# A change to a kernel

A Trainium2 kernel in raw Bass for eight cores. Each change is traced through the code before it is run; then its result is given, and at the end why.

## The inputs

From the reference program:

~~~python
kernel_name = 'mk_sandwich_d1_jaxref_r2_8ec3d5'
~~~

The reference program's inputs, by name, type and shape, before any split over the cores:

~~~text
L0_attn_input_seq: float32 [8, 1024, 512]
L0_attn_w: float32 [512, 2048]
L0_attn_u: float32 [512, 2048]
L0_attn_bias: float32 [2048]
L0_ffn_w_freq_real: float32 [512, 512]
L0_ffn_w_freq_imag: float32 [512, 512]
L0_ffn_bias: float32 [512]
~~~

## The kernel

This version passes the check below. Parts that the changes do not touch are left out, as marked.

~~~python
from contextlib import ExitStack
import concourse.bass as bass
from concourse import mybir
P = 128
F32 = mybir.dt.float32
F32R = mybir.dt.float32r
ALU = mybir.AluOpType
ACT = mybir.ActivationFunctionType
CORES = 8
EPS = 1e-5
C, I, F, O = range(4)
COLUMN_OF_GATE = {I: 0, F: 1, O: 2, C: 3}
def at_least(eng, sem, value):
    if value > 0:
        eng.wait_ge(sem, value)
def basis_columns(D):
    half = D // 2
# ... lines 18 to 24 stand in the diff
    HALF = D // 2
    assert B == P and D == H == 512 and KC == 4
    SPANS, STARTS = basis_columns(D)
# ... lines 28 to 37 left out
    def read_before(t, g):
        if t == 0 or (t, g) == (1, C):
            return None
        return (C, 1) if (t, g) == (1, F) else (g, t - 1 if g == F else t)
    def seed_count(t, g):
        assert t > 0
# ... lines 44 to 68 stand in the diff
        SPREAD_BANK = {C: F, I: I, O: O, F: H_BANK}
        M_BANKS = (X_BANK, X2_BANK, Y_BANK, H_BANK)
# ... lines 71 to 77 stand in the diff
        x_st, h_st, x1_st, y_st = (statistics(n) for n in ("x", "h", "x1", "y"))
        minus_shift = sb("minus_shift", [P, 1])
# ... lines 80 to 82 left out
        X_RING, X2_RING, Y_RING = 5, 3, 2
# ... lines 84 to 87 left out
        gate_c = sb("gate_c", [P, H])
        gate_f = sb("gate_f", [P, H])
        m_sin = gate_f
        m_tmp = [gate_io, gate_c]
        c_state = sb("c_state", [P, H])
        h_tile = sb("h_tile", [P, H])
        blank_hi = left_lo[1]
# ... lines 95 to 101 stand in the diff
        x2_lo = [sb(f"x2_lo{i}", [P, KC, P], F32R) for i in range(X2_RING)]
# ... lines 103 to 153 stand in the diff
            if (kind, t) == ("x", 2):
                return gate_c
            return {"x": gate_f, "h": gate_io, "x2": xn2}[kind]
        landing = {"x": xn, "h": gate_c, "x2": x2}
        def turns_before(kind, t):
            return len([s for s in range(t) if (kind, s) in turned_by_dma])
        x_ring = [x_tile[:, i] for i in range(X_RING - 1)] + [x_late[:]]
        x_at = [x_ring[t % X_RING] for t in range(T)]
# ... lines 162 to 177 stand in the diff
        ident_zeroed = sem("ident_zeroed")
        ident_ready = sem("ident_ready")
# ... lines 180 to 188 stand in the diff
        cols_folded = sem("cols_folded")
        f_hi_ready = sem("f_hi_ready")
        f_lo_ready = sem("f_lo_ready")
# ... lines 192 to 194 left out
        m_done = sem("m_done")
# ... lines 196 to 203 left out
        blocks_written = {kind: sem(f"blocks_written_{kind}") for kind in tile_of}
# ... lines 205 to 208 left out
        x_turned = sem("x_turned")
        x_hi_ready = sem("x_hi_ready")
        x_lo_ready = sem("x_lo_ready")
        x_done = sem("x_done")
        banks_opened = sem("banks_opened")
        seeded = {bank: sem(f"seeded{bank}") for bank in (C, I, F, O)}
        gate_done = sem("gate_done")
        gate_read = {g: sem(f"gate_read{g}") for g in (C, I, F, O)}
        ic_ready = sem("ic_ready")
        fc_ready = sem("fc_ready")
# ... lines 219 to 224 stand in the diff
        x1_ready = sem("x1_ready")
        xn2_ready = sem("xn2_ready")
        x2_folded = sem("x2_folded")
        x2_turned = sem("x2_turned")
# ... lines 229 to 239 left out
        out_ready = {engine: sem(f"out_ready_{engine}") for engine in ("dve", "pool")}
        out_last_ready = sem("out_last_ready")
        block = ctx.enter_context(nc.Block())
        HALVES = (slice(0, HALF), slice(HALF, D))
        LATE_BANKS = (Y_BANK, H_BANK, C, I)
        def y_banks(t):
# ... lines 246 to 278 stand in the diff
            return "dve" if t == T - 4 else "pool"
        @block.sync
        def _(sp):
            def load_x(t):
                if t >= X_RING:
                    sp.wait_ge(out_ready["pool"], t - X_RING + 1)
                sp.dma_start(x_at[t], x[t]).then_inc(x_loaded[t], 16)
            def write_blocks(kind, t):
                if (kind, t) in turned_by_dma:
                    sp.wait_ge(blocks_ready[kind], turns_before(kind, t) + 1)
                    sp.dma_start(blocks_of[kind, t], blocks_in(kind, t)[:]).then_inc(blocks_written[kind], 16)
            def read_blocks(kind, t):
                if (kind, t) in turned_by_dma:
                    sp.wait_ge(blocks_written[kind], 16 * (turns_before(kind, t) + 1))
                    source = blocks_of[kind, t].rearrange("(i c) (p e) -> p c i e", i=NB, p=NB)
# ... lines 294 to 330 stand in the diff
                sp.dma_start(out[t], y_at[t]).then_inc(out_stored[t], 16)
                if t + X_RING < T:
# ... lines 333 to 354 stand in the diff
                write_blocks("h", t)
                read_blocks("h", t)
                write_blocks("x", t + 2)
# ... lines 358 to 368 left out
        def _(pe):
            def turn(bank, tile, turned):
                for k in range(KC):
                    mm = pe.transpose(psum[:, bank, k * P:(k + 1) * P], tile[:, k * P:(k + 1) * P], ident[:])
                mm.then_inc(turned, 1)
            def turn_first_x():
                pe.wait_ge(xn_ready, 1)
                for bank, half, turned in zip((X_BANK, X2_BANK), HALVES, (first_half_turned, x_turned)):
                    for k in range(KC // 2):
                        mm = pe.transpose(psum[:, bank, k * P:(k + 1) * P], xn[:, half][:, k * P:(k + 1) * P], ident[:])
                    mm.then_inc(turned, 1)
# ... lines 380 to 383 left out
            def turn_x2(t):
                pe.wait_ge(x2_folded, 3 * (t + 1))
                if t == 0:
# ... lines 387 to 399 stand in the diff
                load, bank = ("w", g), psum[:, bank_of(t, g), :]
                first_use = t == (1 if g == F else 0)
                hi, lo = (side[0 if t == 0 else 1] for side in (left_hi, left_lo))
                if t == 0:
                    pe.wait_ge(bias_ready, SPREAD_ORDER.index(g) + 1)
# ... lines 405 to 415 left out
                for k in range(KC):
                    if first_use:
                        wait_split(load, k)
                    mm = add_to(bank, hi[:, k, :], w_lo[g][:, k, :], last=t == 0 and k == KC - 1)
                mm.then_inc(x_done, 1)
            def first_x_part():
                load, bank = ("w", C), psum[:, bank_of(0, C), :]
                hi, lo = left_hi[0], left_lo[0]
                pe.wait_ge(bias_ready, SPREAD_ORDER.index(C) + 1)
                pe.wait_ge(first_half_hi_ready, 1)
                for k in range(KC):
                    if k == KC // 2:
# ... lines 428 to 434 stand in the diff
                for k in range(KC):
# ... lines 436 to 445 stand in the diff
                pe.wait_ge(h_hi_ready, t)
# ... lines 447 to 450 left out
                pe.wait_ge(h_lo_ready, t)
                for k in range(KC):
                    add_to(bank, lo[:, k, :], u_hi[g][:, k, :])
                for k in range(KC):
                    if t == 1:
                        wait_split(load, k)
                    mm = add_to(bank, hi[:, k, :], u_lo[g][:, k, :], last=k == KC - 1)
# ... lines 458 to 480 left out
            def feed_forward(t):
                hi, lo = x2_hi_at[t], x2_lo_at[t]
# ... lines 483 to 485 left out
                for n, (bank_index, columns) in enumerate(y_banks(t)):
# ... lines 487 to 492 left out
                    for k in range(KC):
                        mm = add_to(bank, lo[:, k, :], m_hi[:, k, columns], last=k == KC - 1)
                    mm.then_inc(y_done, 1)
# ... lines 496 to 527 stand in the diff
                for j in pair:
# ... lines 529 to 531 left out
            for pair in (G_ORDER[:2], G_ORDER[2:]):
                for d in pair:
                    m_chunks(d, (OPENING, 0))
                for d in pair:
                    m_chunks(d, (1, KC - 1)).then_inc(m_done, 1)
# ... lines 537 to 559 left out
        def wait_turned(eng, kind, t):
# ... lines 561 to 567 stand in the diff
                return (operand[:].rearrange("c k (i r) -> c k i r", i=NB),
# ... lines 569 to 575 stand in the diff
            hi_view, _ = operand_views(hi, kind, t)
            return lo_view, turned_view, hi_view.bitcast(F32)
# ... lines 578 to 587 stand in the diff
            def first_x_hi():
                operand, turned = operand_views(left_hi[0], "x", 0)
                act.wait_ge(first_half_turned, 1)
                act.copy(operand[:, 0], turned[:, 0]).then_inc(first_half_hi_ready, 1)
                act.wait_ge(x_turned, 1)
                act.copy(operand[:, 1], turned[:, 1]).then_inc(x_hi_ready, 1)
            def x_hi(t):
                wait_turned(act, "x", t)
                if t >= 2:
                    act.wait_ge(x_done, x_count(t - 1, O))
                act.copy(*operand_views(left_hi[1], "x", t)).then_inc(x_hi_ready, 1)
            def h_hi(t):
                wait_turned(act, "h", t)
                if t == 0:
                    act.wait_ge(x_done, x_count(0, O))
                else:
                    act.wait_ge(gate_done, h_count(t, O))
                act.copy(*operand_views(left_hi[0], "h", t)).then_inc(h_hi_ready, 1)
# ... lines 606 to 635 left out
            def keep_bias(g):
                act.wait_ge(bias_spread, SPREAD_ORDER.index(g) + 1)
                act.copy(bias_all[:, g, :], psum[:, SPREAD_BANK[g], :]).then_inc(bias_ready, 1)
# ... lines 639 to 657 left out
            def f_hi_part(n):
                act.wait_ge(cols_folded, 3 * (n + 1))
                act.copy(f_hi[:, CHUNK_ORDER[n], :], f_tmp[n % 2][:]).then_inc(f_hi_ready, 1)
# ... lines 661 to 671 left out
            def y_norm(t):
                act.wait_ge(y_offset_ready, 2 * (t + 1))
                if Y_RING <= t < T - LATE:
                    act.wait_ge(out_stored[t - Y_RING], 16)
# ... lines 676 to 682 left out
            def x2_hi_part(t):
                wait_turned(act, "x2", t)
# ... lines 685 to 727 stand in the diff
                    weight_hi(("u", F), n - 1)
# ... lines 729 to 736 stand in the diff
            for t in range(1, T):
# ... lines 738 to 777 left out
        def _(dve):
# ... lines 779 to 789 left out
            def x_stats(t):
                dve.wait_ge(x_loaded[t], 16)
                stats(x_st, t, x_at[t], x_stat)
            def turn_blocks(kind, t):
                if (kind, t) in turned_by_dma:
                    if kind == "x":
                        dve.wait_ge(xn_ready, t + 1)
                        if t == 2:
                            dve.wait_ge(h_lo_ready, 1)
                        else:
                            dve.wait_ge(c_ready, t - 1)
                    if kind == "h":
                        dve.wait_ge(h_ready, t + 1)
                    if kind == "x2":
                        dve.wait_ge(x2_folded, 3 * (t + 1))
                    dve.transpose(blocks_in(kind, t)[:], tile_of[kind][:].rearrange("b (k p c) -> b p k c", k=KC, p=NB)
                                  ).then_inc(blocks_ready[kind], 1)
            def wait_tile_free(kind, t, turned, lo_ready):
                if t > 0 and (kind, t - 1) in turned_by_dma:
                    if landing[kind] is tile_of[kind]:
                        dve.wait_ge(lo_ready, t)
                    else:
                        dve.wait_ge(blocks_ready[kind], turns_before(kind, t))
                elif t > 0:
                    dve.wait_ge(turned, t)
            def x_norm(t):
                wait_tile_free("x", t, x_turned, x_lo_ready)
# ... lines 817 to 823 left out
            def h_lo(t):
# ... lines 825 to 834 stand in the diff
                if t == 0:
                    dve.tensor_mul(c_state[:], gate_io[:], gate_c[:]).then_inc(c_ready, 1)
                else:
                    dve.tensor_mul(gate_io[:], gate_io[:], gate_c[:]).then_inc(ic_ready, 1)
            def cell_fc(t):
                dve.wait_ge(gate_read[F], t)
# ... lines 841 to 845 left out
                dve.tensor_add(c_state[:], gate_f[:], gate_io[:]).then_inc(c_ready, 1)
# ... lines 847 to 853 stand in the diff
                dve.wait_ge(h_ready, t + 1)
                stats(h_st, t, h_tile[:], h_stat)
# ... lines 856 to 863 left out
            def x2_part(t):
                x2_norm(t)
# ... lines 866 to 872 stand in the diff
            def x2_fold(t):
                dve.wait_ge(xn2_ready, t + 1)
                wait_tile_free("x2", t, x2_turned, x2_lo_ready)
                dve.tensor_copy(x2[:, 0:D:HALF], xn2[:, 0:D:HALF]).then_inc(x2_folded, 1)
                dve.tensor_add(x2[:, 1:HALF], xn2[:, 1:HALF], xn2[:, D - 1:HALF:-1]).then_inc(x2_folded, 1)
                dve.tensor_sub(x2[:, HALF + 1:D], xn2[:, 1:HALF], xn2[:, D - 1:HALF:-1]).then_inc(x2_folded, 1)
            def x2_lo_part(t):
                dve.wait_ge(x2_hi_ready, t + 1)
                dve.tensor_sub(*lo_views(x2_lo_at[t], x2_hi_at[t], "x2", t)).then_inc(x2_lo_ready, 1)
# ... lines 882 to 908 left out
            def y_last_norm():
# ... lines 910 to 919 left out
                for half in HALVES:
# ... lines 921 to 932 stand in the diff
            def col_fold(n):
                r = n // 2
                if n % 2 == 0:
                    dve.wait_ge(rows_summed, r + 1)
                else:
                    dve.wait_ge(rows_differed, 2 * (r + 1))
# ... lines 939 to 942 left out
                dve.tensor_copy(f[:, 0:D:HALF], even[:, 0:D:HALF]).then_inc(cols_folded, 1)
                dve.tensor_add(f[:, 1:HALF], even[:, 1:HALF], even[:, D - 1:HALF:-1]).then_inc(cols_folded, 1)
                dve.tensor_sub(f[:, HALF + 1:D], odd[:, D - 1:HALF:-1], odd[:, 1:HALF]).then_inc(cols_folded, 1)
            def f_lo_part(n):
# ... lines 947 to 956 stand in the diff
                                         in1=g_hi[:, j, :].bitcast(F32), op0=ALU.mult, op1=ALU.subtract
                                         ).then_inc(g_lo_ready, 1)
            def m_unfold(n):
                bank, m = psum[:, M_BANKS[G_ORDER[n]], :], m_tmp[n % 2]
                dve.wait_ge(m_done, n + 1)
# ... lines 962 to 968 stand in the diff
            def m_lo_part(n):
                d = G_ORDER[n]
# ... lines 971 to 1021 stand in the diff
                last = t == T - 1
# ... lines 1023 to 1084 left out
        def _(pool):
            def rstd(kind, t, stat, ready, steps=3):
                _, _, ve, r = kind
# ... lines 1088 to 1095 left out
                                   ).then_inc(h_shift_ready, 1)
            def rstd_x1(t):
# ... lines 1098 to 1122 stand in the diff
            pool.memset(minus_half[:], -0.5).then_inc(minus_half_ready, 1)
            pool.memset(ident[:], 0.0).then_inc(ident_zeroed, 1)
# ... lines 1125 to 1145 stand in the diff
                if 2 < t <= T - LATE:
# ... lines 1147 to 1162 left out
def _fourier_basis(n):
    import numpy as np
    half = n // 2
    index = np.outer(np.arange(n), np.arange(n))
    full = np.zeros((n, n))
# ... lines 1168 to 1174 stand in the diff
    def mirrored(a):
        return np.concatenate([np.zeros_like(a[:1]), a[:half:-1]])
    parts = np.stack([real[:half], mirrored(real), imag[:half], mirrored(imag)], axis=1)
    return np.ascontiguousarray(parts.reshape(half // P, P, 4, real.shape[1]))
def kernel(**inputs):
    import numpy as np
    import concourse.bacc as bacc
    from concourse.bass_utils import run_bass_kernel_spmd
# ... lines 1183 to 1201 stand in the diff
                 for kind in ("x", "h", "x2") for t in range(x.shape[0])})
    args.append(nc.dram_tensor("out", in_maps[0]["x"].shape, F32, kind="ExternalOutput").ap())
    build(nc, *args)
    results = run_bass_kernel_spmd(nc, in_maps, core_ids=list(range(CORES))).results
    return np.concatenate([r["out"] for r in results], axis=1)
~~~

## The check

Each version is built for the chip and then run in the instruction-level simulator with its race detector on. The run must end, and the outputs must be finite and agree with the reference within bounds. A version can fail by a data race, a semaphore race, a deadlock, NaN or inf, wrong values, a read of memory that it has not written, or a refusal by the build. The simulator fills memory that was never written with NaN and refuses most reads of bytes that still belong to an earlier tile. The race detector takes semaphore waits and drains, with what follows from them, as order. Queue order serves between TensorE's matmuls and transposes, except in the row-tile case below; on another engine it does not order a compute instruction's write after an earlier compute instruction's read, whatever the distance. It also counts as data races, when nothing orders them, two engines on one PSUM bank and 32-partition quadrant, reads included; two matmuls from different row tiles of one tiling mode into one bank and quadrant; and two Pool instructions in which different Q7 cores both read or both write the same 16 partitions, the cores being counted from each operand's start partition. A wait on an engine's compute instruction covers its earlier compute instructions. Most reads of SBUF or PSUM bytes last written under another tensor's name are refused, padding included.

## Change 1, to the kernel above

~~~diff
--- before.py
+++ after.py
@@ -18,7 +18,7 @@
     spans = [(0, half + 2)] * (half // P) + [(0, D)] + [(half, D)] * (half // P - 1)
     starts = [sum(b - a for a, b in spans[:r]) for r in range(len(spans) + 1)]
     return spans, starts
-def build(nc, x, w, u, gate_bias, spectrum, spectrum_edge, basis, ffn_bias, blocks_of, out):
+def build(nc, x, w, u, gate_bias, spectrum, spectrum_edge, basis_hi, basis_lo, ffn_bias, blocks_of, out):
     T, B, D = x.shape
     H = u.shape[0]
     KC = D // P
@@ -44,25 +44,24 @@
         return t
     W_GATES = [C, I, O, F]
     U_GATES = [C, I, F, O]
-    LOADS = [("w", C), ("w", I), ("w", O), ("spectrum", 0), ("w", F), "basis", ("spectrum", 1)]
-    LOADS += [("u", g) for g in U_GATES]
-    SLOTS = 3
     WEIGHTS = [("w", g) for g in W_GATES] + [("u", g) for g in U_GATES]
     def pieces(load):
         if load == WEIGHTS[0]:
-            return [(slice(k, k + 1), "pool" if k == KC - 2 else "dve") for k in range(KC)]
-        return [(slice(0, 2), "pool"), (slice(2, 4), "dve")]
-    def split_count(load, piece, engine=None):
-        before = [p for l in WEIGHTS[:WEIGHTS.index(load)] for p in pieces(l)] + pieces(load)[:piece + 1]
-        return len([p for p in before if engine in (None, p[1])])
-    def last_split(load, engine):
-        return split_count(load, len(pieces(load)) - 1, engine)
+            return [slice(k, k + 1) for k in range(KC)]
+        return [slice(0, 2), slice(2, 4)]
+    def split_count(load, piece):
+        return sum(len(pieces(l)) for l in WEIGHTS[:WEIGHTS.index(load)]) + piece + 1
+    ALL_SPLIT = split_count(WEIGHTS[-1], len(pieces(WEIGHTS[-1])) - 1)
     LATE = 5
     with ExitStack() as ctx:
         def sb(name, shape, dt=F32, where=ctx):
             return where.enter_context(nc.sbuf_tensor(name, shape, dt))
         def sem(name):
             return ctx.enter_context(nc.semaphore(name))
+        def raw_and_rounded(name, shape, where=ctx):
+            with ExitStack() as loading_raw:
+                raw = sb(name + "_raw", shape, F32, loading_raw)
+            return raw, sb(name, shape, F32R, where)
         psum = ctx.enter_context(nc.psum_tensor("psum", [P, 8, 512], F32))
         H_BANK, X_BANK, X2_BANK, Y_BANK = 4, 5, 6, 7
         SPREAD_ORDER = (C, I, O, F)
@@ -71,7 +70,6 @@
         ident = sb("ident", [P, P])
         minus_half = sb("minus_half", [P, 1])
         warm = sb("warm", [P, 1])
-        ones = sb("ones", [1, P])
         def statistics(name):
             return (sb(name + "_bn", [P, T, 6]), sb(name + "_mv", [P, T, 2]), sb(name + "_ve", [P, T, 1]),
                     sb(name + "_rstd", [P, T, 1]))
@@ -95,7 +93,14 @@
         xn = sb("xn", [P, D])
         bias_all = sb("bias_all", [P, 4, H])
         with ExitStack() as loading:
-            stage = [sb(f"stage{i}", [P, KC, 512], F32, loading) for i in range(SLOTS)]
+            stage = [sb(f"stage{r}", [P, KC, 512], F32, loading) for r in range(2)]
+            bias_row = sb("bias_row", [4, H], F32, loading)
+            bias_hi = sb("bias_hi", [4, H], F32R, loading)
+            bias_lo = sb("bias_lo", [4, H], F32R, loading)
+            pick = sb("pick", [4, 4, P], F32R, loading)
+        with ExitStack() as making_g:
+            g_hi = sb("g_hi", [P, KC, D], F32R, making_g)
+            g_lo = [sb(f"g_lo{j}", [P, D], F32R, making_g) for j in range(KC)]
         xn2 = sb("xn2", [P, D])
         x2 = sb("x2", [P, D])
         x2_hi = [sb(f"x2_hi{i}", [P, KC, P], F32R) for i in range(X2_RING)]
@@ -103,51 +108,44 @@
         x_late = sb("x_late", [P, D])
         y_tile = sb("y_tile", [P, Y_RING, D])
         ffn_bias_all = sb("ffn_bias_all", [P, D])
-        feeding = (2 + 2 * X2_RING + 1 + Y_RING + 1) * D
-        assert feeding <= SLOTS * KC * 512
-        sb("feeding_end", [P, max(1, SLOTS * KC * 512 - feeding)])
+        t_hi_raw, t_hi = raw_and_rounded("t_hi", [P, STARTS[-1]])
+        t_lo_raw, t_lo = raw_and_rounded("t_lo", [P, STARTS[-1]])
         with ExitStack() as folding:
             f_hi = sb("f_hi", [P, KC, D], F32R, folding)
             f_lo = sb("f_lo", [P, KC, D], F32R, folding)
         m_hi = sb("m_hi", [P, KC, D], F32R)
         m_lo = sb("m_lo", [P, KC, D], F32R)
-        w_hi, w_lo = {}, {}
+        w_hi, w_lo, w_raw = {}, {}, {}
         with ExitStack() as input_weights:
             w_hi[C] = sb("w_hi_c", [P, KC, H], F32R, input_weights)
-            w_lo[C] = sb("w_lo_c", [P, KC, H], F32R, input_weights)
+            w_raw[C], w_lo[C] = raw_and_rounded("w_lo_c", [P, KC, H], input_weights)
             w_hi[I] = sb("w_hi_i", [P, KC, H], F32R, input_weights)
         LATE_X2 = 2
         x2_late_hi = [sb(f"x2_late_hi{i}", [P, KC, P], F32R) for i in range(LATE_X2)]
         x2_late_lo = [sb(f"x2_late_lo{i}", [P, KC, P], F32R) for i in range(LATE_X2)]
         y_late = sb("y_late", [P, LATE, D])
         sb("fill_late", [P, 3 * KC * H - (2 * LATE_X2 + LATE) * D])
-        w_lo[I] = sb("w_lo_i", [P, KC, H], F32R)
+        w_raw[I], w_lo[I] = raw_and_rounded("w_lo_i", [P, KC, H])
         for g in (O, F):
             w_hi[g] = sb(f"w_hi{g}", [P, KC, H], F32R)
-            w_lo[g] = sb(f"w_lo{g}", [P, KC, H], F32R)
-        u_hi, u_lo = {}, {}
+            w_raw[g], w_lo[g] = raw_and_rounded(f"w_lo{g}", [P, KC, H])
+        u_hi, u_lo, u_raw = {}, {}, {}
         u_hi[C] = sb("u_hi_c", [P, KC, H], F32R)
-        u_lo[C] = sb("u_lo_c", [P, KC, H], F32R)
-        with ExitStack() as making_m:
-            rows_both = sb("rows", [P, 2, 2, D], F32, making_m)
+        u_raw[C], u_lo[C] = raw_and_rounded("u_lo_c", [P, KC, H])
+        for g in (I, F):
+            u_hi[g] = sb(f"u_hi{g}", [P, KC, H], F32R)
+            u_raw[g], u_lo[g] = raw_and_rounded(f"u_lo{g}", [P, KC, H])
+        with ExitStack() as making_f:
+            rows_both = sb("rows", [P, 2, 2, D], F32, making_f)
             rows = [rows_both[:, i] for i in range(2)]
-            f_tmp = [sb(f"f_tmp{i}", [P, D], F32, making_m) for i in range(2)]
-            edge = sb("edge", [P, 2, D], F32, making_m)
-            assert 8 * D == 2 * KC * H
-            t_hi = sb("t_hi", [P, STARTS[-1]], F32R, making_m)
-            t_lo = sb("t_lo", [P, STARTS[-1]], F32R, making_m)
-            g_lo = [sb(f"g_lo{j}", [P, D], F32R, making_m) for j in range(2)]
-            sb("fill_f", [P, 2 * KC * H - 2 * STARTS[-1] - 2 * D], F32, making_m)
-            g_lo += [sb(f"g_lo{j}", [P, D], F32R, making_m) for j in range(2, KC)]
-            g_hi = sb("g_hi", [P, KC, D], F32R, making_m)
-            sb("fill_o", [P, 2 * D], F32, making_m)
-        for g in (I, F, O):
-            u_hi[g] = sb(f"u_hi{g}", [P, KC, H], F32R)
-            u_lo[g] = sb(f"u_lo{g}", [P, KC, H], F32R)
+            f_tmp = [sb(f"f_tmp{i}", [P, D], F32, making_f) for i in range(2)]
+            edge = sb("edge", [P, 2, D], F32, making_f)
+        u_hi[O] = sb("u_hi_o", [P, KC, H], F32R)
+        u_raw[O], u_lo[O] = raw_and_rounded("u_lo_o", [P, KC, H])
         BLOCK = 32
         NB = P // BLOCK
         turned_by_dma = {("x", t) for t in range(2, T)}
-        turned_by_dma |= {("h", t) for t in range(T - 1)}
+        turned_by_dma |= {("h", t) for t in range(1, T - 1)}
         turned_by_dma |= {("x2", t) for t in range(1, T - 1)}
         tile_of = {"x": xn, "h": h_tile, "x2": x2}
         def blocks_in(kind, t):
@@ -162,16 +160,21 @@
         x2_hi_at = [x2_hi[t % X2_RING] for t in range(T - LATE_X2)] + x2_late_hi
         x2_lo_at = [x2_lo[t % X2_RING] for t in range(T - LATE_X2)] + x2_late_lo
         y_at = [y_tile[:, t % Y_RING] for t in range(T - LATE)] + [y_late[:, i] for i in range(LATE)]
-        bias_row = rows_both[0:1].rearrange("p a b n -> p (a b) n")
-        hi_of, lo_of = {"w": w_hi, "u": u_hi}, {"w": w_lo, "u": u_lo}
+        hi_of, lo_of, raw_of = {"w": w_hi, "u": u_hi}, {"w": w_lo, "u": u_lo}, {"w": w_raw, "u": u_raw}
         bias_loaded = sem("bias_loaded")
         x_loaded = [sem(f"x_loaded{t}") for t in range(T)]
         first_loaded = [sem(f"first_loaded{k}") for k in range(KC)]
-        stage_loaded = [sem(f"stage_loaded{i}") for i in range(SLOTS)]
+        weight_loaded = {load: sem(f"loaded_{load[0]}{load[1]}") for load in WEIGHTS[1:]}
+        spectrum_loaded = [sem(f"spectrum_loaded{r}") for r in range(2)]
+        basis_hi_loaded = sem("basis_hi_loaded")
+        basis_lo_loaded = sem("basis_lo_loaded")
         edge_loaded = sem("edge_loaded")
         ffn_bias_loaded = sem("ffn_bias_loaded")
         out_stored = [sem(f"out_stored{t}") for t in range(T)]
-        ones_ready = sem("ones_ready")
+        pick_filled = sem("pick_filled")
+        pick_ready = sem("pick_ready")
+        bias_hi_ready = sem("bias_hi_ready")
+        bias_lo_ready = sem("bias_lo_ready")
         bias_spread = sem("bias_spread")
         bias_ready = sem("bias_ready")
         blank_ready = sem("blank_ready")
@@ -180,9 +183,7 @@
         minus_half_ready = sem("minus_half_ready")
         warm_ready = sem("warm_ready")
         split_hi = sem("split_hi")
-        split_lo = {"dve": sem("split_lo_dve"), "pool": sem("split_lo_pool")}
-        t_hi_ready = sem("t_hi_ready")
-        t_lo_ready = {"dve": sem("t_lo_ready_dve"), "pool": sem("t_lo_ready_pool")}
+        split_lo = sem("split_lo")
         rows_summed = sem("rows_summed")
         rows_differed = sem("rows_differed")
         edge_placed = sem("edge_placed")
@@ -219,6 +220,7 @@
         c_ready = sem("c_ready")
         tanh_c_ready = sem("tanh_c_ready")
         h_ready = sem("h_ready")
+        h_turned = sem("h_turned")
         h_hi_ready = sem("h_hi_ready")
         h_lo_ready = sem("h_lo_ready")
         h_shift_ready = sem("h_shift_ready")
@@ -246,33 +248,16 @@
             if t == T - 1:
                 return list(zip((F, O), HALVES))
             return [(LATE_BANKS[max(0, t - (T - LATE))], slice(0, D))]
-        T_DVE = slice(STARTS[KC // 2] + HALF, STARTS[-1])
-        T_POOL = slice(0, STARTS[KC // 2])
         WARM_PRODUCTS = 5
         G_ORDER = (2, 0, 1, 3)
         def m_count(bank):
             return G_ORDER.index(M_BANKS.index(bank)) + 1
         CHUNK_ORDER = [r for pair in range(KC // 2) for r in (pair, pair + KC // 2)]
-        def stage_of(load):
-            return stage[LOADS.index(load) % SLOTS]
-        def wait_loaded(eng, load):
-            n = LOADS.index(load)
-            earlier = len([m for m in range(1, n + 1) if m % SLOTS == n % SLOTS])
-            eng.wait_ge(stage_loaded[n % SLOTS], 16 * earlier)
-        def wait_piece_loaded(eng, load, piece):
-            if load == LOADS[0]:
+        def wait_loaded(eng, load, piece):
+            if load == WEIGHTS[0]:
                 eng.wait_ge(first_loaded[piece], 16)
             else:
-                wait_loaded(eng, load)
-        def wait_split_all(eng):
-            eng.wait_ge(split_lo["dve"], last_split(WEIGHTS[-1], "dve"))
-            eng.wait_ge(split_lo["pool"], last_split(WEIGHTS[-1], "pool"))
-        def wait_gate_place_free(eng, load):
-            if load == ("u", I):
-                eng.wait_ge(cols_folded, 3 * KC)
-                eng.wait_ge(f_lo_ready, KC)
-            if load in (("u", F), ("u", O)):
-                eng.wait_ge(m_done, KC)
+                eng.wait_ge(weight_loaded[load], 16)
         def flat(tile):
             return tile[:].rearrange("p k n -> p (k n)")
         def out_engine(t):
@@ -294,37 +279,19 @@
                     place = landing[kind][:].rearrange("c (i e) -> c i e", i=NB)
                     for p in range(NB):
                         sp.dma_start(place[p * BLOCK:(p + 1) * BLOCK], source[p]).then_inc(landed[kind], 16)
-            def load(which):
-                n = LOADS.index(which)
-                if n >= SLOTS:
-                    before = LOADS[n - SLOTS]
-                    if before == "basis":
-                        for engine in ("dve", "pool"):
-                            sp.wait_ge(t_lo_ready[engine], 1)
-                    elif before[0] == "spectrum":
-                        sp.wait_ge(rows_summed, before[1] + 1)
-                        sp.wait_ge(rows_differed, 2 * (before[1] + 1))
-                    else:
-                        for engine in ("dve", "pool"):
-                            sp.wait_ge(split_lo[engine], last_split(before, engine))
-                place = stage[n % SLOTS]
-                arrived = stage_loaded[n % SLOTS]
-                if which == "basis":
-                    flat = place[:].rearrange("p k n -> p (k n)")
-                    sp.dma_start(flat[:, 0:STARTS[-1]], basis).then_inc(arrived, 16)
-                elif which[0] == "spectrum":
-                    sp.dma_start(place[:], spectrum[which[1]]).then_inc(arrived, 16)
+            def load(load):
+                place = raw_of[load[0]][load[1]]
+                source = (w if load[0] == "w" else u).rearrange("(k p) n -> p k n", p=P)
+                column = COLUMN_OF_GATE[load[1]] * H
+                if load == ("u", O):
+                    sp.wait_ge(f_lo_ready, KC)
+                if load == WEIGHTS[0]:
+                    for k in range(KC):
+                        sp.dma_start(place[:, k, :], source[:, k, column:column + H]).then_inc(first_loaded[k], 16)
                 else:
-                    source = (w if which[0] == "w" else u).rearrange("(k p) n -> p k n", p=P)
-                    column = COLUMN_OF_GATE[which[1]] * H
-                    if n == 0:
-                        for k in range(KC):
-                            if k == KC // 2:
-                                load_x(1)
-                            sp.dma_start(place[:, k, :], source[:, k, column:column + H]
-                                         ).then_inc(first_loaded[k], 16)
-                    else:
-                        sp.dma_start(place[:], source[:, :, column:column + H]).then_inc(arrived, 16)
+                    sp.dma_start(place[:], source[:, :, column:column + H]).then_inc(weight_loaded[load], 16)
+            def load_spectrum(r):
+                sp.dma_start(stage[r][:], spectrum[r]).then_inc(spectrum_loaded[r], 16)
             def store(t):
                 engine = out_engine(t)
                 sp.wait_ge(out_ready[engine], len([s for s in range(t + 1) if out_engine(s) == engine]))
@@ -333,22 +300,24 @@
                     load_x(t + X_RING)
             load_x(0)
             load(("w", C))
-            load(LOADS[1])
+            load_x(1)
+            load(("w", I))
+            load(("w", O))
+            load_spectrum(0)
             sp.dma_start(edge[0:1], spectrum_edge).then_inc(edge_loaded, 16)
-            for which in LOADS[2:6]:
-                load(which)
-            load(("spectrum", 1))
-            write_blocks("h", 0)
+            load(("w", F))
+            load_spectrum(1)
+            sp.dma_start(t_hi_raw[:], basis_hi).then_inc(basis_hi_loaded, 16)
+            sp.dma_start(t_lo_raw[:], basis_lo).then_inc(basis_lo_loaded, 16)
             load(("u", C))
             load_x(2)
-            read_blocks("h", 0)
             load(("u", I))
+            load(("u", F))
             load_x(3)
-            load(("u", F))
+            load(("u", O))
             write_blocks("x", 2)
-            load(("u", O))
             read_blocks("x", 2)
-            wait_split_all(sp)
+            sp.wait_ge(m_done, KC)
             sp.dma_start(ffn_bias_all[:], ffn_bias.partition_broadcast(P)).then_inc(ffn_bias_loaded, 16)
             load_x(X_RING - 1)
             for t in range(1, T - 1):
@@ -387,13 +356,12 @@
                     pe.wait_ge(m_unfolded, 3 * m_count(X2_BANK))
                 at_least(pe, x2_lo_ready, t)
                 turn(X2_BANK, x2, x2_turned)
+            def piece_with(load, k):
+                return next(n for n, ks in enumerate(pieces(load)) if ks.start <= k < ks.stop)
             def wait_split(load, k):
-                piece = next(n for n, (ks, _) in enumerate(pieces(load)) if ks.start <= k < ks.stop)
-                engine = pieces(load)[piece][1]
-                pe.wait_ge(split_lo[engine], split_count(load, piece, engine))
+                pe.wait_ge(split_lo, split_count(load, piece_with(load, k)))
             def wait_split_hi(load, k):
-                piece = next(n for n, (ks, _) in enumerate(pieces(load)) if ks.start <= k < ks.stop)
-                pe.wait_ge(split_hi, split_count(load, piece))
+                pe.wait_ge(split_hi, split_count(load, piece_with(load, k)))
             def add_to(bank, left, right, last=False):
                 return pe.matmul(bank, left, right, start=False, stop=last, skip_group_check=True)
             def x_part(t, g):
@@ -428,7 +396,7 @@
                         pe.wait_ge(x_hi_ready, 1)
                     wait_split_hi(load, k)
                     add_to(bank, hi[:, k, :], w_hi[C][:, k, :])
-                    if 0 < k < KC - 1:
+                    if 0 < k:
                         wait_split(load, k - 1)
                         add_to(bank, hi[:, k - 1, :], w_lo[C][:, k - 1, :])
                 pe.wait_ge(x_lo_ready, 1)
@@ -436,10 +404,8 @@
                     if k == KC // 2:
                         turn_x(1)
                     add_to(bank, lo[:, k, :], w_hi[C][:, k, :])
-                for k in range(KC // 2, KC):
-                    wait_split(load, k)
-                    mm = add_to(bank, hi[:, k, :], w_lo[C][:, k, :], last=k == KC - 1)
-                mm.then_inc(x_done, 1)
+                wait_split(load, KC - 1)
+                add_to(bank, hi[:, KC - 1, :], w_lo[C][:, KC - 1, :], last=True).then_inc(x_done, 1)
             def h_part(t, g):
                 load, bank = ("u", g), psum[:, g, :]
                 hi, lo = left_hi[0], left_lo[0]
@@ -496,32 +462,39 @@
             def blank_products(bank):
                 return pe.matmul(psum[:, bank, :], blank_hi[:, 0, :], flat(blank_hi), start=True, stop=True)
             def spread_bias(g):
-                pe.matmul(psum[:, SPREAD_BANK[g], :], ones[:], bias_row[:, COLUMN_OF_GATE[g], :], start=True, stop=True
-                          ).then_inc(bias_spread, 1)
+                bank, row = psum[:, SPREAD_BANK[g], :], pick[:, COLUMN_OF_GATE[g], :]
+                pe.matmul(bank, row, bias_hi[:], start=True, stop=False)
+                pe.matmul(bank, row, bias_lo[:], start=False, stop=True).then_inc(bias_spread, 1)
+            def turn_h0():
+                pe.wait_ge(h_ready, 1)
+                pe.wait_ge(bias_ready, SPREAD_ORDER.index(F) + 1)
+                turn(H_BANK, h_tile, h_turned)
             pe.wait_ge(blank_ready, 1)
             blank_products(C).then_inc(banks_opened, 1)
             for _ in range(WARM_PRODUCTS):
                 blank_products(Y_BANK)
-            pe.wait_ge(ones_ready, 1)
-            pe.wait_ge(bias_loaded, 16)
-            spread_bias(C)
-            spread_bias(I)
+            pe.wait_ge(pick_ready, 1)
+            pe.wait_ge(bias_hi_ready, 1)
+            pe.wait_ge(bias_lo_ready, 1)
+            for g in SPREAD_ORDER:
+                spread_bias(g)
             pe.wait_ge(ident_ready, 1)
             turn_first_x()
             first_x_part()
-            spread_bias(O)
-            spread_bias(F)
             x_part(1, C)
             x_part(0, I)
             x_part(0, O)
             x_part(1, I)
             x_part(1, F)
             x_part(1, O)
-            pe.wait_ge(t_lo_ready["dve"], 1)
+            turn_h0()
             pe.wait_ge(x_lo_ready, 2)
+            pe.wait_ge(basis_hi_loaded, 16)
+            pe.wait_ge(basis_lo_loaded, 16)
             for j in G_ORDER:
+                if M_BANKS[j] == H_BANK:
+                    pe.wait_ge(h_lo_ready, 1)
                 g_chunks(j, (OPENING,))
-            pe.wait_ge(t_lo_ready["pool"], 1)
             for j in G_ORDER:
                 g_chunks(j, (0,))
             for pair in (G_ORDER[:2], G_ORDER[2:]):
@@ -561,7 +534,7 @@
             if (kind, t) in turned_by_dma:
                 eng.wait_ge(landed[kind], NB * 16 * (turns_before(kind, t) + 1))
             else:
-                turned = {"x": x_turned, "x2": x2_turned}[kind]
+                turned = {"x": x_turned, "x2": x2_turned, "h": h_turned}[kind]
                 eng.wait_ge(turned, len([s for s in range(t + 1) if (kind, s) not in turned_by_dma]))
         def operand_views(operand, kind, t):
             if (kind, t) in turned_by_dma:
@@ -569,7 +542,7 @@
                         landing[kind][:].rearrange("c (i k r) -> c k i r", i=NB, k=KC))
             if (kind, t) == ("x", 0):
                 return operand[:].rearrange("p (a k) n -> p a (k n)", a=2), psum[:, X_BANK:X2_BANK + 1, 0:HALF]
-            bank = {"x": X_BANK, "x2": X2_BANK}[kind]
+            bank = {"x": X_BANK, "x2": X2_BANK, "h": H_BANK}[kind]
             return flat(operand), psum[:, bank, :]
         def lo_views(lo, hi, kind, t):
             lo_view, turned_view = operand_views(lo, kind, t)
@@ -578,10 +551,9 @@
         @block.scalar
         def _(act):
             def weight_hi(load, piece):
-                wait_piece_loaded(act, load, piece)
-                wait_gate_place_free(act, load)
-                ks = pieces(load)[piece][0]
-                act.copy(hi_of[load[0]][load[1]][:, ks, :], stage_of(load)[:, ks, :]).then_inc(split_hi, 1)
+                wait_loaded(act, load, piece)
+                ks, (kind, g) = pieces(load)[piece], load
+                act.copy(hi_of[kind][g][:, ks, :], raw_of[kind][g][:, ks, :]).then_inc(split_hi, 1)
             def weights_hi(load):
                 for piece in range(len(pieces(load))):
                     weight_hi(load, piece)
@@ -685,43 +657,42 @@
                 if X2_RING <= t < T - LATE_X2:
                     act.wait_ge(y_done, t - X2_RING + 1)
                 act.copy(*operand_views(x2_hi_at[t], "x2", t)).then_inc(x2_hi_ready, 1)
-            act.dma_start(bias_row, gate_bias.rearrange("(a g n) -> a g n", a=1, g=4)).then_inc(bias_loaded, 16)
+            act.dma_start(bias_row[:], gate_bias.rearrange("(g n) -> g n", g=4)).then_inc(bias_loaded, 16)
             act.wait_ge(minus_half_ready, 1)
             act.activation(warm[:], minus_half[:], ACT.Sigmoid).then_inc(warm_ready, 1)
+            act.wait_ge(bias_loaded, 16)
+            act.copy(bias_hi[:], bias_row[:]).then_inc(bias_hi_ready, 1)
             keep_bias(C)
             seed(1, C)
             weight_hi(("w", C), 0)
-            keep_bias(I)
             weight_hi(("w", C), 1)
             first_x_hi()
             weight_hi(("w", C), 2)
             weight_hi(("w", C), 3)
-            x_hi(1)
+            keep_bias(I)
             keep_bias(O)
             keep_bias(F)
+            x_hi(1)
             weights_hi(("w", I))
             gate(0, C)
             weights_hi(("w", O))
             seed(1, F)
             gate(0, I)
             seed(1, I)
+            weight_hi(("w", F), 0)
             edge_row()
-            weight_hi(("w", F), 0)
             tanh_c(0)
             weight_hi(("w", F), 1)
             gate(0, O)
             f_hi_part(0)
             seed(1, O)
-            wait_loaded(act, "basis")
-            act.copy(t_hi[:], flat(stage_of("basis"))[:, 0:STARTS[-1]]).then_inc(t_hi_ready, 1)
             for n in range(1, KC):
                 f_hi_part(n)
-            weight_hi(("u", C), 0)
+            h_hi(0)
+            weights_hi(("u", C))
             for j in G_ORDER:
                 g_hi_part(j)
-            h_hi(0)
-            weight_hi(("u", C), 1)
-            weight_hi(("u", I), 0)
+            weights_hi(("u", I))
             for n in range(KC):
                 m_sin_part(n)
                 if n in (1, 2):
@@ -729,8 +700,6 @@
                 if n == KC - 1:
                     weights_hi(("u", O))
                 m_hi_part(n)
-                if n == 0:
-                    weight_hi(("u", I), 1)
             x_hi(2)
             gate(1, C)
             seed(2, C)
@@ -825,10 +794,13 @@
                 dve.wait_ge(h_hi_ready, t + 1)
                 dve.tensor_sub(*lo_views(left_lo[0], left_hi[0], "h", t)).then_inc(h_lo_ready, 1)
             def weight_lo(load, piece):
-                ks, engine = pieces(load)[piece]
+                ks, (kind, g) = pieces(load)[piece], load
                 dve.wait_ge(split_hi, split_count(load, piece))
-                dve.tensor_sub(lo_of[load[0]][load[1]][:, ks, :], stage_of(load)[:, ks, :],
-                               hi_of[load[0]][load[1]][:, ks, :].bitcast(F32)).then_inc(split_lo["dve"], 1)
+                dve.tensor_sub(lo_of[kind][g][:, ks, :], raw_of[kind][g][:, ks, :],
+                               hi_of[kind][g].bitcast(F32)[:, ks, :]).then_inc(split_lo, 1)
+            def weights_lo(load):
+                for piece in range(len(pieces(load))):
+                    weight_lo(load, piece)
             def cell_ic(t):
                 dve.wait_ge(gate_read[C], t + 1)
                 dve.wait_ge(gate_read[I], t + 1)
@@ -847,7 +819,7 @@
             def cell_h(t):
                 dve.wait_ge(tanh_c_ready, t + 1)
                 dve.wait_ge(gate_read[O], t + 1)
-                wait_tile_free("h", t, None, h_lo_ready)
+                wait_tile_free("h", t, h_turned, h_lo_ready)
                 at_least(dve, x1_ready, t)
                 dve.tensor_mul(h_tile[:], gate_io[:], gate_c[:]).then_inc(h_ready, 1)
             def h_stats(t):
@@ -866,7 +838,7 @@
                 x2_fold(t)
             def x2_norm(t):
                 if t == 0:
-                    wait_split_all(dve)
+                    dve.wait_ge(m_done, KC)
                 at_least(dve, x2_folded, 3 * t)
                 at_least(dve, blocks_written["x2"], 16 * turns_before("x2", t))
                 normalize(x1_st, t, xn2[:], x_at[t], x1_rstd_ready).then_inc(xn2_ready, 1)
@@ -921,12 +893,16 @@
                     dve.scalar_tensor_tensor(out=y_at[t][:, half], in0=y_at[t][:, half], scalar=r[:, t, :],
                                              in1=x_at[t][:, half], op0=ALU.mult, op1=ALU.add
                                              ).then_inc(out_last_ready, 1)
+            def row_sums(r):
+                place = stage[r]
+                dve.wait_ge(spectrum_loaded[r], 16)
+                if r > 0:
+                    dve.wait_ge(cols_folded, 3 * (2 * r - 1))
+                dve.tensor_add(rows[0][:], place[:, 0:KC:2, :], place[:, 1:KC:2, :]).then_inc(rows_summed, 1)
             def row_differences(r):
-                place = stage_of(("spectrum", r))
-                wait_loaded(dve, ("spectrum", r))
-                if r == 0:
-                    dve.wait_ge(bias_ready, 4)
-                else:
+                place = stage[r]
+                dve.wait_ge(spectrum_loaded[r], 16)
+                if r > 0:
                     dve.wait_ge(cols_folded, 3 * 2 * r)
                 dve.tensor_sub(rows[1][:, 0, :], place[:, 2, :], place[:, 3, :]).then_inc(rows_differed, 1)
                 dve.tensor_sub(rows[1][:, 1, :], place[:, 1, :], place[:, 0, :]).then_inc(rows_differed, 1)
@@ -947,10 +923,6 @@
                 r = CHUNK_ORDER[n]
                 dve.wait_ge(f_hi_ready, n + 1)
                 dve.tensor_sub(f_lo[:, r, :], f_tmp[n % 2][:], f_hi[:, r, :].bitcast(F32)).then_inc(f_lo_ready, 1)
-            def t_lo_part():
-                dve.wait_ge(t_hi_ready, 1)
-                dve.tensor_sub(t_lo[:, T_DVE], flat(stage_of("basis"))[:, T_DVE], t_hi[:, T_DVE].bitcast(F32)
-                               ).then_inc(t_lo_ready["dve"], 1)
             def g_lo_part(j):
                 dve.wait_ge(g_hi_ready, G_ORDER.index(j) + 1)
                 dve.scalar_tensor_tensor(out=g_lo[j][:], in0=psum[:, M_BANKS[j], :], scalar=1.0 / D,
@@ -962,7 +934,8 @@
                 dve.wait_ge(m_sin_ready, n + 1)
                 at_least(dve, m_lo_ready, n - 1)
                 dve.wait_ge(h_ready, 1)
-                dve.wait_ge(blocks_written["x" if m is gate_c else "h"], 16)
+                if m is gate_c:
+                    dve.wait_ge(blocks_written["x"], 16)
                 dve.tensor_copy(m[:, 0:D:HALF], bank[:, 0:D:HALF]).then_inc(m_unfolded, 1)
                 dve.tensor_add(m[:, 1:HALF], bank[:, 1:HALF], m_sin[:, 1:HALF]).then_inc(m_unfolded, 1)
                 dve.tensor_sub(m[:, D - 1:HALF:-1], bank[:, 1:HALF], m_sin[:, 1:HALF]).then_inc(m_unfolded, 1)
@@ -971,51 +944,54 @@
                 dve.wait_ge(m_hi_ready, n + 1)
                 dve.tensor_sub(m_lo[:, d, :], m_tmp[n % 2][:], m_hi[:, d, :].bitcast(F32)).then_inc(m_lo_ready, 1)
             dve.memset(blank_hi.bitcast(F32)[:], 0.0).then_inc(blank_ready, 1)
-            dve.memset(ones[:], 1.0).then_inc(ones_ready, 1)
             x_stats(0)
+            dve.wait_ge(bias_hi_ready, 1)
+            dve.tensor_sub(bias_lo[:], bias_row[:], bias_hi.bitcast(F32)[:]).then_inc(bias_lo_ready, 1)
             x_norm(0)
             weight_lo(("w", C), 0)
-            x_stats(1)
             weight_lo(("w", C), 1)
             x_lo(0)
+            weight_lo(("w", C), 2)
+            x_stats(1)
+            weight_lo(("w", C), 3)
             x_norm(1)
-            weight_lo(("w", C), 3)
             x_lo(1)
-            weight_lo(("w", I), 1)
-            weight_lo(("w", O), 1)
+            weights_lo(("w", I))
+            weights_lo(("w", O))
+            row_sums(0)
             row_differences(0)
             cell_ic(0)
             col_fold(0)
             col_fold(1)
-            weight_lo(("w", F), 1)
+            weights_lo(("w", F))
             cell_h(0)
-            turn_blocks("h", 0)
             f_lo_part(0)
-            t_lo_part()
             f_lo_part(1)
+            row_sums(1)
             row_differences(1)
             col_fold(2)
             col_fold(3)
             f_lo_part(2)
             f_lo_part(3)
+            h_lo(0)
+            weights_lo(("u", C))
             x_stats(2)
             for j in G_ORDER:
                 g_lo_part(j)
-            h_lo(0)
             x_norm(2)
             turn_blocks("x", 2)
-            weight_lo(("u", C), 1)
+            weights_lo(("u", I))
             m_unfold(0)
             m_lo_part(0)
             m_unfold(1)
-            weight_lo(("u", I), 1)
+            weight_lo(("u", F), 0)
             m_lo_part(1)
             m_unfold(2)
             weight_lo(("u", F), 1)
             m_lo_part(2)
             m_unfold(3)
             m_lo_part(3)
-            weight_lo(("u", O), 1)
+            weights_lo(("u", O))
             x_lo(2)
             h_stats(0)
             for t in range(1, T):
@@ -1098,25 +1074,6 @@
                 rstd(x1_st, t, x1_stat, x1_rstd_ready)
             def rstd_y(t):
                 rstd(y_st, t, y_stat, y_rstd_ready, steps=1)
-            def weight_lo(load):
-                piece = next(n for n, (_, engine) in enumerate(pieces(load)) if engine == "pool")
-                ks = pieces(load)[piece][0]
-                pool.wait_ge(split_hi, split_count(load, piece))
-                pool.tensor_tensor(lo_of[load[0]][load[1]][:, ks, :], stage_of(load)[:, ks, :],
-                                   hi_of[load[0]][load[1]][:, ks, :].bitcast(F32), ALU.subtract
-                                   ).then_inc(split_lo["pool"], 1)
-            def t_lo_part():
-                pool.wait_ge(t_hi_ready, 1)
-                pool.tensor_tensor(t_lo[:, T_POOL], flat(stage_of("basis"))[:, T_POOL],
-                                   t_hi[:, T_POOL].bitcast(F32), ALU.subtract).then_inc(t_lo_ready["pool"], 1)
-            def row_sums(r):
-                place = stage_of(("spectrum", r))
-                wait_loaded(pool, ("spectrum", r))
-                if r == 0:
-                    pool.wait_ge(bias_ready, 4)
-                else:
-                    pool.wait_ge(cols_folded, 3 * (2 * r - 1))
-                pool.tensor_tensor(rows[0][:], place[:, 0:KC:2, :], place[:, 1:KC:2, :], ALU.add).then_inc(rows_summed, 1)
             def take_from_residual(t):
                 pool.wait_ge(y_normed, t + 1)
                 pool.tensor_tensor(y_at[t], x_at[t], y_at[t], ALU.subtract).then_inc(out_ready["pool"], 1)
@@ -1125,21 +1082,14 @@
             pool.wait_ge(ident_zeroed, 1)
             pool.affine_select(out=ident[:], in_=ident[:], compare_op=ALU.not_equal, fill=1.0, base=0,
                                pattern=[[-1, P]], channel_multiplier=1).then_inc(ident_ready, 1)
+            pool.memset(pick.bitcast(F32)[:], 1.0).then_inc(pick_filled, 1)
+            pool.wait_ge(pick_filled, 1)
+            pool.affine_select(out=pick[:], in_=pick.bitcast(F32)[:], compare_op=ALU.is_equal, fill=0.0,
+                               base=0, pattern=[[-1, 4], [0, P]], channel_multiplier=1).then_inc(pick_ready, 1)
             pool.wait_ge(minus_half_ready, 1)
             rstd_x(0)
             rstd_x(1)
-            weight_lo(("w", C))
-            weight_lo(("w", I))
-            weight_lo(("w", O))
-            row_sums(0)
-            weight_lo(("w", F))
-            row_sums(1)
-            t_lo_part()
             rstd_x(2)
-            weight_lo(("u", C))
-            weight_lo(("u", I))
-            weight_lo(("u", F))
-            weight_lo(("u", O))
             rstd_h(0)
             rstd_x1(0)
             for t in range(1, T):
@@ -1168,7 +1118,12 @@
     full[:half + 1, :half + 1] = np.cos(2.0 * np.pi * (index[:half + 1, :half + 1] % n) / n)
     full[half + 1:, half + 1:] = np.sin(2.0 * np.pi * (index[1:half, 1:half] % n) / n)
     spans, _ = basis_columns(n)
-    return np.concatenate([full[r * P:(r + 1) * P, a:b] for r, (a, b) in enumerate(spans)], axis=1).astype(np.float32)
+    table = np.concatenate([full[r * P:(r + 1) * P, a:b] for r, (a, b) in enumerate(spans)], axis=1)
+    def twelve_bits(a):
+        fraction, exponent = np.frexp(a)
+        return np.ldexp(np.round(fraction * 2.0 ** 12) / 2.0 ** 12, exponent).astype(np.float32)
+    high = twelve_bits(table)
+    return high, twelve_bits(table - high)
 def _spectrum_layout(real, imag):
     import numpy as np
     half = real.shape[0] // 2
@@ -1183,19 +1138,21 @@
     x = np.asarray(inputs["L0_attn_input_seq"])
     real, imag = np.asarray(inputs["L0_ffn_w_freq_real"]), np.asarray(inputs["L0_ffn_w_freq_imag"])
     half = real.shape[0] // 2
+    basis_hi, basis_lo = _fourier_basis(real.shape[0])
     shared = {
         "w": inputs["L0_attn_w"],
         "u": inputs["L0_attn_u"],
         "gate_bias": inputs["L0_attn_bias"],
         "spectrum": _spectrum_layout(real, imag),
         "spectrum_edge": np.stack([real[half], imag[half]])[None],
-        "basis": _fourier_basis(real.shape[0]),
+        "basis_hi": basis_hi,
+        "basis_lo": basis_lo,
         "ffn_bias": inputs["L0_ffn_bias"],
     }
     shared = {n: np.ascontiguousarray(a) for n, a in shared.items()}
     rows = x.shape[1] // CORES
     in_maps = [{"x": np.ascontiguousarray(x[:, c * rows:(c + 1) * rows, :]), **shared} for c in range(CORES)]
-    nc = bacc.Bacc("TRN2", target_bir_lowering=False, num_devices=CORES)
+    nc = bacc.Bacc("TRN2", target_bir_lowering=False, num_devices=CORES, dynamic_dma_scratch_size=4096)
     args = [nc.dram_tensor(n, a.shape, mybir.dt.from_np(a.dtype), kind="ExternalInput").ap()
             for n, a in in_maps[0].items()]
     args.append({(kind, t): nc.dram_tensor(f"blocks_{kind}{t}", [P, x.shape[2]], F32, kind="Internal").ap()
~~~

### Trace

1. Hunks in order.
   - The signature takes `basis_hi, basis_lo`. Staging slots and Pool splits go; `pieces` and `split_count` change; `ALL_SPLIT` and `raw_and_rounded` are new; `ones` goes.
   - The `loading` region holds two stages, `bias_row`, `bias_hi`, `bias_lo` and `pick`. `making_g` overlays it.
   - `t_hi`, `t_lo`, every `w_lo` and every `u_lo` come from `raw_and_rounded`. `making_f` overlays `u_hi[O]` and `u_lo[O]`.
   - ("h", 0) leaves `turned_by_dma`. Semaphores are per load, plus `h_turned`, `pick_*` and `bias_*_ready`.
   - SP loads go straight to raw tensors. PE spreads bias through `pick`, gains `turn_h0`, and waits on the basis DMAs.
   - ACT loses the copy into `t_hi`. DVE takes all the low splits and `row_sums`, and loses `t_lo_part`. Pool loses its splits and builds `pick`.
   - The host rounds the basis to two parts, and the scratch becomes 4096.

2. Space. Does it grow too far? `STARTS[-1]` is 258+258+512+256 = 1284 elements, or 5136 bytes, so the two tables add 10272 bytes of their own. `loading` is 8+8+2+2+2+2 = 24 KiB, the old stage size. The u region is 16+32+16 = 64 KiB, as before (16+48). Scratch falls from 16 KiB, the carveout the Trainium skill's SBUF page states, to 4 KiB, which returns 12288 bytes. Growth is smaller than that, so space closes.

3. Overlay of `loading`. From its start come `xn2` 0-2, `x2` 2-4, `x2_hi` 4-10, `x2_lo` 10-16, `x_late` 16-18, `y_tile` 18-22 and `ffn_bias_all` 22-24 KiB. `load_x(X_RING - 1)` and the ffn bias load follow `sp.wait_ge(m_done, KC)`. `x2_norm(0)` has `dve.wait_ge(m_done, KC)`. The M products read `g_hi` and `g_lo`, and bias reads are far earlier in PE order, so those are covered.

4. `g_lo` over `stage1`: could DVE overwrite rows still being read? `g_lo_part` waits `g_hi_ready`, which follows products that use the folded chunks. Those come from `cols_folded`, after `rows_differed`. The G product lines are left out, but the data flow is through f. This closes as far as printed.

5. `making_f` under `u[O]`: `rows` is 8 KiB, `f_tmp` 4, `edge` 4. The raw of `u_lo[O]` covers `f_tmp` and `edge`. `load(("u", O))` has `sp.wait_ge(f_lo_ready, KC)`, and `f_lo_part` waits `f_hi_ready`, so both readers of `f_tmp` are done. `u_hi[O]` over `rows` is written by ACT long after it waited on `cols_folded`. Covered.

6. In-place weight splits. For ("w", I): SP writes `w_raw[I]`; ACT reads `raw_of[kind][g]` after `weight_loaded` reaches 16 and increments `split_hi`. DVE waits `split_count`: pieces of C are 4, so I gives 5 and 6, O 7 and 8, F 9 and 10, and u C 11 and 12, up to 18. ACT's order w C, I, O, F, u C, I, F, O matches `WEIGHTS`. DVE then reads the raw name and writes `lo_of[kind][g]` over the same bytes, element for element. PE reads `w_lo` after `split_lo`; those bytes were last written under `w_lo`. The names agree here.

7. Bias spread. `pick` is filled with 1.0; `affine_select` keeps it where partition minus row index is 0, giving a one-hot row over four partitions. `bias_hi` and `bias_lo` sum to the bias in one bank, `start=True` then `False`. `pick_ready`, `bias_hi_ready` and `bias_lo_ready` are all waited on. Values close.

8. Does `turn_h0` deadlock or clash? H_BANK holds F's spread; PE waits `bias_ready` 4. It waits `h_ready` 1 from `cell_h(0)`, which needs gates and `tanh_c(0)`, all reached from PE work issued before. DVE reaches `cell_h(0)` after `weights_lo(("w", F))`, whose second ACT piece follows `tanh_c(0)`, which needs only `cell_ic(0)`, earlier on DVE. `h_hi(0)` waits `h_turned` 1. For j = 3, PE waits `h_lo_ready` 1 before reusing H_BANK; `h_lo(0)` precedes `g_lo_part` on DVE. No cycle. `cell_h(1)` waits `h_turned` 1, also met.

9. `m_unfold` loses the `blocks_written["h"]` wait. `m_tmp[0]` is `gate_io`, the block source of h; with ("h", 0) off the DMA path, nothing stores it then. `dve.wait_ge(h_ready, 1)` remains for the read in `cell_h(0)`. Closed.

10. The basis tables: who writes `t_hi` before PE reads it? The helper is
   `with ExitStack() as loading_raw: raw = sb(name + "_raw", shape, F32, loading_raw)`, then
   `return raw, sb(name, shape, F32R, where)`.
   The raw tensor is released and the second tensor takes its bytes under another name. SP writes `sp.dma_start(t_hi_raw[:], basis_hi)` and `sp.dma_start(t_lo_raw[:], basis_lo)`.

11. The removed writers are `act.copy(t_hi[:], flat(stage_of("basis"))...)` and both `t_lo_part` functions, `dve.tensor_sub(t_lo[:, T_DVE], ...)` and Pool's counterpart. No printed line of the new version writes `t_hi` or `t_lo`, and unlike `weight_lo` in step 6 nothing rewrites them in place.

12. What does PE read? The body of `g_chunks` is left out, hence untouched by the diff. The names `t_hi_raw` and `t_lo_raw` did not exist before, so unchanged code can only use `t_hi` and `t_lo`. PE waits `basis_hi_loaded` 16 and `basis_lo_loaded` 16, then `g_chunks(j, (OPENING,))`, first j = 2. The order is right and the bytes are right, 12-bit values from the host. However, they were last written under `t_hi_raw`, and the check refuses most reads of bytes last written under another tensor's name. A wait does not alter that. The read occurs on every schedule.

13. Weighing. Steps 2 to 9 close without a fault on the printed lines. Step 12 is met on every schedule, at the first G product. A build rule about unrounded F32R operands is a lesser possibility that the Trainium skill does not state. The forecast is that the run will stop at the read of `t_hi`, whose bytes still belong to `t_hi_raw`.

Verdict before the run: it reads memory that it has not written, or goes out of bounds (chance of passing: 7 in 100).

### Result

The version read memory that it had not written, or went out of bounds.

~~~text
RuntimeError: Attempt to read data for sbuf tensor t_hi (id: 64) accessed memory that's potentially conflicting with
  - t_hi_raw (line 58, 
~~~

## Trying a fix

Steps 10 to 12 found it. The message's `t_hi` (id: 64) is the tensor step 12 has PE read; its `t_hi_raw`, with line 58, is what SP wrote. The message is cut there. `t_lo` has the same slip. Both need an in-place write under the rounded name.

~~~diff
--- before.py
+++ after.py
@@ -185,4 +185,6 @@
         split_hi = sem("split_hi")
         split_lo = sem("split_lo")
+        t_hi_ready = sem("t_hi_ready")
+        t_lo_ready = sem("t_lo_ready")
         rows_summed = sem("rows_summed")
         rows_differed = sem("rows_differed")
@@ -490,6 +492,6 @@
             turn_h0()
             pe.wait_ge(x_lo_ready, 2)
-            pe.wait_ge(basis_hi_loaded, 16)
-            pe.wait_ge(basis_lo_loaded, 16)
+            pe.wait_ge(t_hi_ready, 1)
+            pe.wait_ge(t_lo_ready, 1)
             for j in G_ORDER:
                 if M_BANKS[j] == H_BANK:
@@ -687,4 +689,6 @@
             f_hi_part(0)
             seed(1, O)
+            act.wait_ge(basis_hi_loaded, 16)
+            act.copy(t_hi[:], t_hi_raw[:]).then_inc(t_hi_ready, 1)
             for n in range(1, KC):
                 f_hi_part(n)
@@ -967,4 +971,6 @@
             cell_h(0)
             f_lo_part(0)
+            dve.wait_ge(basis_lo_loaded, 16)
+            dve.tensor_copy(t_lo[:], t_lo_raw[:]).then_inc(t_lo_ready, 1)
             f_lo_part(1)
             row_sums(1)
~~~

Each copy reads the raw name after its DMA and writes the same elements under the rounded name, as `weight_lo` does, and PE waits for both. The 12-bit parts should survive rounding. SP issues both loads without a prior wait, so no cycle forms, and space is unchanged. Two semaphores are added. The remaining risk is a later fault, around the new overlays or the shifted `h` counts in left-out lines, which the first stop hid. Chance of passing: 80 in 100.

The patched version passed the check.

The run confirms that writes of `t_hi` and `t_lo` under their own names cure the refused read, and that no second fault stood behind it; the patched version was not run on a chip. PE's two new waits order real writers. It gives up part of the change: ACT and DVE pass over both tables again, though without a subtraction. No run tested the `t_lo` pair alone. The two copies rewrite bytes that were already the intended ones, so for this fault the patch only quiets the check.

## Why change 1 failed

The rule is the check's: most reads of bytes last written under another tensor's name are refused, whatever waits stand before them. Before the change, `act.copy(t_hi[:], ...)` and the two `t_lo_part` functions wrote the tables (of `t_lo`, all but columns 516 to 771) under the names that PE reads, out of a separate stage.

In the repair, `act.copy(t_hi[:], t_hi_raw[:])` and `dve.tensor_copy(t_lo[:], t_lo_raw[:])` write in place after their loads.

On a chip the DMA had landed before PE read, since the skill's DMA page says the full 16 means all data landed, and the host had already rounded both parts to twelve bits. The bytes would be the intended ones, so only the checker objects; not run.

The trace in hindsight. Steps 10 to 12 decided it, and the pass of the patched version bears them out: only the writers of the two tables and PE's waits for them were altered.

Step 5's cover holds: SP's wait for `f_lo_ready` to reach `KC`, 4, ends DVE's reads of `f_tmp`, and each `f_lo_part` comes after ACT's `f_hi_ready`.

Step 12's reader rested on a left-out body, and step 4 partly on left-out product lines. Step 2's arithmetic recounts correctly: 2 × 5136 = 10272 bytes against 12288 returned. Whether the build would take F32R operands that only a DMA wrote under their own name stays open, because the patched version writes them with ACT and DVE.

To carry over. When a change replaces a copy or split by a direct load into a tensor that shares its place with another name, check that some instruction writes the bytes under the name that the consumer reads; a wait on the load does not do that.
